# A change to a kernel

A Trainium2 kernel in Tile for eight cores. Each change is traced through the code before it is run; then its result is given, and at the end why.

## The inputs

From the reference program:

~~~python
kernel_name = 'mk_conv_attn_hybrid_d2_conv_nhwc1024_r4_87fbb2'
~~~

The reference program's inputs, by name, type and shape, before any split over the cores:

~~~text
x: bfloat16 [1, 32, 32, 256]
L0_conv_gate_w: bfloat16 [256, 8]
L0_conv_w1: bfloat16 [8, 256, 1024]
L0_conv_w3: bfloat16 [8, 256, 1024]
L0_conv_w2: bfloat16 [8, 1024, 256]
L1_attn_Wqkv: bfloat16 [256, 768]
L1_attn_bqkv: bfloat16 [768]
L1_attn_Wo: bfloat16 [256, 256]
L1_attn_bo: bfloat16 [256]
L1_ffn_router_w: bfloat16 [8, 256]
L1_ffn_w1: bfloat16 [256, 4096]
L1_ffn_w2: bfloat16 [4096, 256]
~~~

## The kernel

This version passes the check below.

~~~python
import contextlib
import ml_dtypes
import numpy as np
import concourse.bass as bass
from concourse import mybir
BF = mybir.dt.bfloat16
F32 = mybir.dt.float32
I32 = mybir.dt.int32
AF = mybir.ActivationFunctionType
ALU = mybir.AluOpType
AX = mybir.AxisListType
G8 = [list(range(8))]
CORES = ("core_a", "core_b", "hbm")
def input_shard_spec():
    return {
        "L0_conv_w1": (CORES, None, None),
        "L0_conv_w3": (CORES, None, None),
        "L0_conv_w2": (CORES, None, None),
    }
def kernel(tc, ins, outs):
    nc = tc.nc
    out = outs[0]
    x_d = ins["x"].rearrange("z s b f -> (z s b) f")
    out_d = out.rearrange("z s b f -> (z s b) f")
    tab = np.zeros((8, 128, 34), ml_dtypes.bfloat16)
    p = np.arange(128)[:, None]
    c = np.arange(16)[None, :]
    for r in range(8):
        tab[r, :, :16] = 8 * (p % 16) + p // 16 <= 8 * c + r
        tab[r, :, 16 + r] = 1.0
        tab[r, :, 24:25] = 16 * (p % 8) + p // 8
        tab[r, :, 25] = r
        tab[r, :, 26:] = np.kron(np.eye(8), np.ones((16, 1)))
    tab_d = nc.inline_tensor(tab, name="ranktab")
    with contextlib.ExitStack() as ctx:
        ctx.enter_context(tc.manual_schedule())
        wp = ctx.enter_context(tc.tile_pool(name="wp", bufs=1))
        sp = ctx.enter_context(tc.tile_pool(name="sp", bufs=4))
        pm = ctx.enter_context(tc.tile_pool(name="pm", bufs=2, space=bass.MemoryType.PSUM))
        first = contextlib.ExitStack()
        pw = first.enter_context(tc.tile_pool(name="pw", bufs=1, space=bass.MemoryType.PSUM))
        pg = first.enter_context(tc.tile_pool(name="pg", bufs=5, space=bass.MemoryType.PSUM))
        dr = ctx.enter_context(tc.tile_pool(name="dr", bufs=1, space=bass.MemoryType.DRAM))
        def T(shape, dt, name):
            return wp.tile(shape, dt, name=name)
        def PG(dt=F32, cols=512):
            return pg.tile([128, cols], dt, name="pG", tag="pG")
        def PM(dt=F32, cols=512):
            return pm.tile([128, cols], dt, name="pM", tag="pM")
        pwt = pw.tile([128, 512], F32, name="pW")
        def warm(src, n, cols=512, dst=None):
            dst = pwt if dst is None else dst
            for _ in range(n):
                nc.tensor.matmul(dst[:, 0:cols], src[:, 0:128], src[:, 0:cols], start=True, stop=True)
        ident = T([128, 128], BF, "ident")
        nc.vector.memset(ident[:], 1.0)
        zer = T([128, 512], BF, "zer")
        nc.vector.memset(zer[:], 0.0)
        ones = T([128, 128], BF, "ones")
        nc.vector.memset(ones[:], 1.0)
        s1 = T([128, 9], F32, "s1")
        nc.vector.memset(s1[:, 6:8], 0.0)
        nc.vector.memset(s1[:, 8:9], 256e-5)
        mhalf = T([128, 2], F32, "mhalf")
        nc.vector.memset(mhalf[:], -0.5)
        gav = T([128, 128], BF, "gav")
        nc.vector.memset(gav[:], 2.0 ** -13)
        pmone = T([128, 2], BF, "pmone")
        nc.vector.memset(pmone[:, 0:1], 1.0)
        nc.vector.memset(pmone[:, 1:2], -1.0)
        epsr = T([1, 3, 6], BF, "epsr")
        nc.vector.memset(epsr[:], 0.0)
        left = np.float32(1e-5)
        for i in range(3):
            part = ml_dtypes.bfloat16(left)
            left = left - np.float32(part)
            nc.vector.memset(epsr[:, i, 2:6:3], float(part))
        nc.gpsimd.affine_select(out=ident[:], in_=ident[:], pattern=[[-1, 128]], compare_op=ALU.is_equal, fill=0.0,
                                base=0, channel_multiplier=1)
        tri = T([128, 128], BF, "tri")
        nc.gpsimd.affine_select(out=tri[:], in_=ones[:], pattern=[[1, 128]], compare_op=ALU.is_gt, fill=0.0,
                                base=0, channel_multiplier=-1)
        iol = T([128, 256], BF, "iol")
        nc.gpsimd.iota(iol[:], [[1, 256]], base=1, channel_multiplier=0, allow_small_or_imprecise_dtypes=True)
        ior = T([128, 256], BF, "ior")
        nc.gpsimd.iota(ior[:], [[-1, 256]], base=256, channel_multiplier=0, allow_small_or_imprecise_dtypes=True)
        sidx = T([128, 4], F32, "sidx")
        nc.gpsimd.iota(sidx[:, 0:2], [[128, 2]], base=1, channel_multiplier=1, allow_small_or_imprecise_dtypes=True)
        nc.gpsimd.iota(sidx[:, 2:4], [[-128, 2]], base=256, channel_multiplier=-1, allow_small_or_imprecise_dtypes=True)
        nc.gpsimd.affine_select(out=gav[:], in_=gav[:], pattern=[[-8, 16], [0, 8]], compare_op=ALU.is_ge, fill=0.0,
                                base=0, channel_multiplier=1)
        nc.gpsimd.affine_select(out=gav[:], in_=gav[:], pattern=[[8, 16], [0, 8]], compare_op=ALU.is_ge, fill=0.0,
                                base=7, channel_multiplier=-1)
        xh = [T([128, 4, 256], BF, f"xh{h}") for h in range(2)]
        xt = [xh[q // 2][:, 2 * (q % 2):2 * (q % 2) + 2, :] for q in range(4)]
        xv = x_d.rearrange("(j m r) f -> m j (r f)", j=8, r=8)
        nc.sync.dma_start(out=xh[0][:].rearrange("p r f -> p (r f)"), in_=xv[:, :, 0:1024])
        nc.scalar.dma_start(out=xh[1][:].rearrange("p r f -> p (r f)"), in_=xv[:, :, 1024:2048])
        w1 = T([128, 2, 1024], BF, "w1")
        w3 = T([128, 2, 1024], BF, "w3")
        w2 = T([128, 8, 256], BF, "w2")
        pid = nc.sync.partition_id()
        rt = T([128, 34], BF, "rt")
        nc.sync.dma_start(out=rt[:], in_=tab_d[bass.ds(pid, 1)].rearrange("o p c -> (o p) c"))
        gw = T([128, 2, 9], BF, "gw")
        nc.scalar.dma_start(out=gw[:, :, 0:8], in_=ins["L0_conv_gate_w"].rearrange("(k p) e -> p k e", p=128))
        nc.scalar.preload_act_table(AF.Silu)
        nc.scalar.dma_start(out=w1[:], in_=ins["L0_conv_w1"].rearrange("e (k p) f -> p (e k) f", p=128))
        nc.sync.dma_start(out=w3[:], in_=ins["L0_conv_w3"].rearrange("e (k p) f -> p (e k) f", p=128))
        nc.sync.dma_start(out=w2[:], in_=ins["L0_conv_w2"].rearrange("e (k p) f -> p (e k) f", p=128))
        xo = T([128, 256], BF, "xo")
        nc.sync.dma_start(
            out=xo[:],
            in_=x_d.rearrange("(j m r) f -> r m j f", j=8, r=8)[bass.ds(pid, 1)].rearrange("o m j f -> (o m) j f"))
        wqkv = T([128, 2, 768], BF, "wqkv")
        nc.sync.dma_start(out=wqkv[:], in_=ins["L1_attn_Wqkv"].rearrange("(k p) f -> p k f", p=128))
        bqk = T([128, 6], BF, "bqk")
        nc.sync.dma_start(out=bqk[:], in_=ins["L1_attn_bqkv"].rearrange("(k p) -> p k", p=128))
        hmx = T([128, 8, 128], BF, "hmx")
        bo_row = T([1, 256], BF, "bo_row")
        nc.sync.dma_start(out=bo_row[:], in_=ins["L1_attn_bo"].rearrange("(o f) -> o f", o=1))
        wo = T([128, 2, 256], BF, "wo")
        nc.sync.dma_start(out=wo[:], in_=ins["L1_attn_Wo"].rearrange("(k p) f -> p k f", p=128))
        rw = T([8, 256], BF, "rw")
        nc.sync.dma_start(out=rw[:], in_=ins["L1_ffn_router_w"][:, :])
        f1 = T([128, 2, 4096], BF, "f1")
        f1v = ins["L1_ffn_w1"].rearrange("(k p) f -> p k f", p=128)
        f2 = T([128, 32, 256], BF, "f2")
        f2v = ins["L1_ffn_w2"].rearrange("(k p) f -> p k f", p=128)
        def load_f1(e0, e1):
            nc.sync.dma_start(out=f1[:, :, 512 * e0:512 * e1], in_=f1v[:, :, 512 * e0:512 * e1])
        def load_f2(e0, e1):
            nc.sync.dma_start(out=f2[:, 4 * e0:4 * e1, :], in_=f2v[:, 4 * e0:4 * e1, :])
        load_f1(0, 2)
        load_f2(0, 2)
        warm(zer, 5)
        xps = [PG(BF, 1024) for _ in range(3)]
        flipped = {(0, 0): (0, 0), (0, 1): (0, 512), (0, 2): (1, 0), (0, 3): (1, 256),
                   (1, 0): (0, 256), (1, 1): (2, 0), (1, 2): (2, 256), (1, 3): (2, 512)}
        xn = [[T([128, 256], BF, "xn00"), T([128, 256], BF, "xn01"), T([128, 512], BF, "xn02")],
              [T([128, 256], BF, "xn10"), T([128, 768], BF, "xn11")]]
        def xnorm(k, r, nr):
            if r < 2:
                return xn[k][0][:, 128 * r:128 * (r + nr)]
            if k == 1:
                return xn[1][1][:, 128 * r - 256:128 * (r + nr) - 256]
            if r < 4:
                return xn[0][1][:, 128 * r - 256:128 * (r + nr) - 256]
            return xn[0][2][:, 128 * r - 512:128 * (r + nr) - 512]
        sums = PM()
        nc.tensor.matmul(sums[:, 0:6], zer[0:1, 0:128], zer[0:1, 0:6], start=True, stop=False, skip_group_check=True)
        gps = PM()
        for i in range(3):
            nc.tensor.matmul(gps[:, 0:6], ones[0:1, :], epsr[:, i, :], start=(i == 0), stop=False, skip_group_check=True)
        sq = [T([128, 2, 256], BF, f"sq{q}") for q in range(4)]
        turns = [(q, k, r) for q in range(4) for k in range(2) for r in range(2)]
        def flip(n):
            for q, k, r in turns[:n]:
                i, o = flipped[k, q]
                nc.tensor.transpose(xps[i][:, o + 128 * r:o + 128 * r + 128], xt[q][:, r, 128 * k:128 * k + 128], ident[:])
            del turns[:n]
        def sumup(q, i):
            src = (xt[q], sq[q])[i]
            for k in range(2):
                for r in range(2):
                    nc.tensor.matmul(sums[:, 3 * k + 2 * i:3 * k + i + 2], src[:, r, 128 * k:128 * k + 128], pmone[:, 0:2 - i],
                                     start=False, stop=(q == 3 and i == 1 and r == 1), skip_group_check=True)
        for q in range(4):
            if q < 3:
                nc.vector.tensor_tensor(sq[q][:], xt[q], xt[q], ALU.mult)
            else:
                nc.scalar.activation(sq[q][:], xt[q], AF.Square)
        sumup(0, 0)
        sumup(1, 0)
        flip(2)
        sumup(0, 1)
        flip(2)
        sumup(1, 1)
        sumup(2, 0)
        sumup(3, 0)
        sumup(2, 1)
        sumup(3, 1)
        flip(5)
        mv = [T([128, 6], BF, f"mv{i}") for i in range(2)]
        nc.vector.tensor_copy(mv[0][:], sums[:, 0:6])
        nc.vector.tensor_tensor(mv[1][:], sums[:, 0:6], mv[0][:], ALU.subtract)
        for i in range(2):
            nc.tensor.matmul(gps[:, 0:6], gav[:], mv[i][:], start=False, stop=(i == 1), skip_group_check=True)
        flip(7)
        warm(zer, 3)
        gs = T([128, 6], F32, "gs")
        nc.vector.tensor_copy(gs[:], gps[:, 0:6])
        gv = T([128, 2], F32, "gv")
        nc.vector.tensor_tensor(gv[:], gs[:, 0:6:3], gs[:, 1:6:3], ALU.mult)
        nc.vector.tensor_tensor(gv[:], gv[:], gs[:, 2:6:3], ALU.add)
        gwm = T([128, 2, 8], BF, "gwm")
        nc.vector.tensor_tensor(gwm[:], gw[:, :, 0:8], rt[:, 16:24].unsqueeze(1).broadcast_to((128, 2, 8)), ALU.mult)
        gwf = T([128, 2], F32, "gwf")
        nc.vector.tensor_reduce(gwf[:], gwm[:], AX.X, ALU.add)
        nc.vector.tensor_copy(gw[:, :, 8], gwf[:])
        grs = T([128, 2], F32, "grs")
        nc.gpsimd.tensor_tensor(grs[:], gv[:], mhalf[:], ALU.pow)
        gnb = T([128, 2], F32, "gnb")
        nc.gpsimd.tensor_tensor(gnb[:], gs[:, 1:6:3], grs[:], ALU.mult)
        for k, dst, src in ((0, xn[0][0], xps[0][:, 0:256]), (1, xn[1][0], xps[0][:, 256:512]),
                            (0, xn[0][1], xps[0][:, 512:768]), (0, xn[0][2], xps[1][:, 0:512])):
            nc.vector.tensor_scalar(dst[:], src, gs[:, 3 * k:3 * k + 1], grs[:, k:k + 1], ALU.subtract, ALU.mult)
        nc.scalar.activation(xn[1][1][:], xps[2][:, 0:768], AF.Identity, bias=gnb[:, 1:2], scale=grs[:, 1:2])
        snd = T([128, 8, 256], BF, "snd")
        ew = T([128, 8], F32, "ew")
        def glu_f(f, rhs, n, hT, pool=False):
            if n <= 256:
                ps = PG()
                pa, pb = ps[:, 0:n], ps[:, 256:256 + n]
            else:
                pa, pb = PG()[:, 0:n], PG()[:, 0:n]
            for w, o in ((w1, pa), (w3, pb)):
                for k in range(2):
                    nc.tensor.matmul(o, w[:, k, 128 * f:128 * f + 128], rhs(k), start=(k == 0), stop=(k == 1))
            sl = sp.tile([128, 512], BF, name="sl", tag="sl")
            nc.scalar.activation(sl[:, 0:n], pa, AF.Silu)
            if pool:
                h3 = sp.tile([128, 256], BF, name="h3", tag="h3")
                nc.scalar.copy(h3[:, 0:n], pb)
                nc.gpsimd.tensor_tensor(hT[:, f, 0:n], sl[:, 0:n], h3[:, 0:n], ALU.mult)
            return sl, pb, n, hT, f, pool
        def glu_m(t):
            sl, pb, n, hT, f, pool = t
            if not pool:
                nc.vector.tensor_tensor(hT[:, f, 0:n], sl[:, 0:n], pb, ALU.mult)
        def scaled(dst, ps, r, i):
            if i % 2 == 0:
                nc.vector.tensor_scalar(dst, ps, ew[:, r:r + 1], None, ALU.mult)
            else:
                nc.scalar.activation(dst, ps, AF.Copy, scale=ew[:, r:r + 1])
        def down(pss, hT, fs):
            for i, ps in enumerate(pss):
                for f in fs:
                    nc.tensor.matmul(ps[:, 0:256], hT[:, f, 128 * i:128 * i + 128], w2[:, f, :], start=(f == 0), stop=(f == 7))
        hT0 = T([128, 8, 256], BF, "hT0")
        rhs0 = lambda k: xnorm(k, 0, 2)
        g = [glu_f(f, rhs0, 256, hT0) for f in range(1)]
        lg = PM()
        for r in range(8):
            for k in range(2):
                nc.tensor.matmul(lg[:, 9 * r:9 * r + 9], xnorm(k, r, 1), gw[:, k, :], start=(k == 0), stop=(k == 1))
        g += [glu_f(f, rhs0, 256, hT0, f == 2) for f in range(1, 3)]
        lall = lg[:, 0:72].rearrange("p (r e) -> p r e", e=9)
        m1 = T([128, 8], F32, "m1")
        nc.vector.tensor_reduce(m1[:], lall[:, :, 0:8], AX.X, ALU.max)
        l2 = T([128, 8, 8], F32, "l2")
        nc.vector.tensor_tensor(l2[:], lall[:, :, 0:8], m1[:].unsqueeze(2).broadcast_to((128, 8, 8)), ALU.is_ge)
        nc.vector.scalar_tensor_tensor(l2[:], l2[:], -1e30, lall[:, :, 0:8], ALU.mult, ALU.add)
        m2 = T([128, 8], F32, "m2")
        nc.vector.tensor_reduce(m2[:], l2[:], AX.X, ALU.max)
        sel = T([128, 8], BF, "sel")
        nc.vector.tensor_tensor(sel[:], lall[:, :, 8], m2[:], ALU.is_ge)
        g += [glu_f(f, rhs0, 256, hT0, f == 2) for f in range(3, 4)]
        sps = PM()
        nc.tensor.matmul(sps[:, 0:6], tri[:], sel[:, 2:8], start=True, stop=False)
        for a, o in ((0, 1), (0, 2), (1, 2), (5, 4), (5, 3), (4, 3)):
            nc.tensor.matmul(sps[:, o:o + 1], ones[:], sel[:, 2 + a:3 + a], start=False, stop=((a, o) == (4, 3)))
        nc.tensor.matmul(sps[:, 8:14], ones[:], sel[:, 2:8], start=True, stop=True)
        g += [glu_f(f, rhs0, 256, hT0, True) for f in range(4, 5)]
        glu_m(g[0])
        glu_m(g[1])
        c1 = T([128, 8], F32, "c1")
        nc.vector.tensor_tensor(c1[:], lall[:, :, 8], m1[:], ALU.is_ge)
        q = T([128, 6], F32, "q")
        nc.vector.scalar_tensor_tensor(q[:], sps[:, 0:6], 1.0, sel[:, 2:8], ALU.add, ALU.mult)
        qb = T([128, 6], BF, "qb")
        nc.gpsimd.tensor_copy(qb[:], q[:])
        qd = dr.tile([6, 128], BF, name="qd")
        nc.sync.dma_start(out=qd[:].rearrange("o p -> p o"), in_=qb[:])
        load_f1(2, 6)
        qrow = T([128, 6, 128], BF, "qrow")
        nc.sync.dma_start(out=qrow[:].rearrange("s o p -> s (o p)"),
                          in_=qd[:].rearrange("o p -> (o p)").unsqueeze(0).broadcast_to((128, 768)))
        load_f2(2, 6)
        S = T([128, 2, 4, 128], BF, "S")
        for t, o in ((0, 0), (0, 1), (0, 2), (0, 3), (1, 0), (1, 1), (1, 2), (1, 3)):
            r = o + 2 * t
            nc.vector.tensor_scalar(S[:, t, o, :], (iol if r < 3 else ior)[:, 128 * t:128 * t + 128], q[:, r:r + 1], None, ALU.is_equal)
            if o % 2 == 1:
                f = 2 + (4 * t + o) // 2
                if f < 5:
                    glu_m(g[f])
                else:
                    g.append(glu_f(f, rhs0, 256, hT0))
                    glu_m(g[f])
        for f in (6, 7):
            g.append(glu_f(f, rhs0, 256, hT0, f == 6))
            glu_m(g[f])
        d = T([128, 8], F32, "d")
        nc.gpsimd.tensor_tensor(d[:], m1[:], m2[:], ALU.subtract)
        th = T([128, 8], F32, "th")
        nc.scalar.activation(th[:], d[:], AF.Tanh, scale=0.5)
        nc.gpsimd.tensor_tensor(c1[:], c1[:], th[:], ALU.mult)
        c2 = T([128, 8], F32, "c2")
        nc.gpsimd.tensor_scalar(c2[:], th[:], -0.5, 0.5, ALU.mult, ALU.add)
        nc.gpsimd.tensor_tensor(c2[:], c2[:], sel[:], ALU.mult)
        nc.gpsimd.tensor_tensor(ew[:], c1[:], c2[:], ALU.add)
        nc.gpsimd.tensor_copy(hmx[:], rt[:, 26:34].unsqueeze(2).broadcast_to((128, 8, 128)))
        PT = T([128, 8, 16, 128], BF, "PT")
        for j in range(1, 8):
            nc.gpsimd.memset(PT[:, j].rearrange("p h (m q) -> p h m q", q=8)[:, :, :, 0:j], 0.0)
        cn = T([128, 4], F32, "cn")
        nc.vector.tensor_reduce(cn[:, 0:1], sps[:, 8:14], AX.X, ALU.add)
        nc.vector.tensor_reduce(cn[:, 1:3], sps[:, 8:16].rearrange("p (a b) -> p a b", a=2)[:, :, 0:2], AX.X, ALU.add)
        nc.vector.tensor_reduce(cn[:, 3:4], cn[:, 1:3], AX.X, ALU.max)
        cnt = T([128, 1], I32, "cnt")
        nc.vector.scalar_tensor_tensor(cnt[:], cn[:, 3:4], 2.0, cn[:, 0:1], ALU.mult, ALU.max)
        xsp = [PG(), PG()]
        for k in range(2):
            for t in range(2):
                for o in range(4):
                    r = 2 + o + 2 * t
                    nc.tensor.matmul(xsp[k][:, 128 * t:128 * t + 128], xt[r // 2][:, r % 2, 128 * k:128 * k + 128],
                                     S[:, t, o, :], start=(o == 0), stop=(o == 3))
        xs = T([128, 2, 256], BF, "xs")
        nc.scalar.activation(xs[:, 0, :], xsp[0][:, 0:256], AF.Identity, bias=gnb[:, 0:1], scale=grs[:, 0:1])
        nc.vector.tensor_scalar(xs[:, 1, :], xsp[1][:, 0:256], gs[:, 3:4], grs[:, 1:2], ALU.subtract, ALU.mult)
        dp0 = PM()
        down([dp0], hT0, range(8))
        hT1 = T([128, 8, 256], BF, "hT1")
        rhs1 = lambda k: xs[:, k, :]
        ST = T([128, 2, 4, 128], BF, "ST")
        for f in range(8):
            t = glu_f(f, rhs1, 256, hT1)
            if f == 0:
                scaled(snd[:, 0, :], dp0[:, 0:256], 0, 0)
            glu_m(t)
        for t, o0, o1 in ((0, 0, 3), (0, 3, 4), (1, 0, 1), (1, 1, 4)):
            c = t + 2 * int(o0 + 2 * t >= 3)
            nc.vector.tensor_scalar(ST[:, t, o0:o1, :], qrow[:, o0 + 2 * t:o1 + 2 * t, :], sidx[:, c:c + 1], None, ALU.is_equal)
        dps = [PM(), PM()]
        down(dps, hT1, range(7))
        down(dps, hT1, (7,))
        dp1 = PG()
        for f in range(8):
            nc.tensor.matmul(dp1[:, 0:256], hT0[:, f, 128:256], w2[:, f, :], start=(f == 0), stop=(f == 7))
        ys = T([128, 2, 256], BF, "ys")
        nc.scalar.copy(ys[:, 0, :], dps[0][:, 0:256])
        nc.vector.tensor_copy(ys[:, 1, :], dps[1][:, 0:256])
        scaled(snd[:, 1, :], dp1[:, 0:256], 1, 1)
        for i, r in enumerate((2, 3, 6, 7, 4, 5)):
            ps = PM() if i in (2, 3) else PG()
            ts = [t for t in range(2) if 0 <= r - 2 - 2 * t < 4]
            for t in ts:
                nc.tensor.matmul(ps[:, 0:256], ST[:, t, r - 2 - 2 * t, :], ys[:, t, :], start=(t == ts[0]), stop=(t == ts[-1]))
            scaled(snd[:, r, :], ps[:, 0:256], r, i)
        cv = nc.values_load(cnt[0:1, 0:1], skip_runtime_bounds_check_because="only compared with a constant")
        with tc.If(cv > 256, preferred_fallthrough_block=False):
            hT2 = T([128, 8, 512], BF, "hT2")
            for r0, nr in ((4, 4), (2, 2)):
                for f in range(8):
                    rhs = lambda k: xnorm(k, r0, nr)
                    glu_m(glu_f(f, rhs, 128 * nr, hT2))
                for i in range(nr):
                    ps = PM()
                    for f in range(8):
                        nc.tensor.matmul(ps[:, 0:256], hT2[:, f, 128 * i:128 * i + 128], w2[:, f, :], start=(f == 0), stop=(f == 7))
                    scaled(snd[:, r0 + i, :], ps[:, 0:256], r0 + i, i)
        rcv = T([128, 8, 256], BF, "rcv")
        with tc.collective(replica_groups=G8, shared_outs=[rcv[:]], sems=1) as cc:
            inc = cc.remote_dma_broadcast_einops(rcv[:], snd[:], remote_sem=cc.sems[0], rearrange="R p S f -> S p R f")
            cc.wait_inc(cc.sems[0], inc, acquire=[rcv[:]])
        first.close()
        pg = ctx.enter_context(tc.tile_pool(name="pq", bufs=3, space=bass.MemoryType.PSUM))
        def PQ(dt=F32, cols=1024):
            return pg.tile([128, cols], dt, name="pQ", tag="pQ")
        def busy(n):
            warm(zer, n, dst=PQ())
        rps = PM(BF, 1024)
        for k in range(2):
            nc.tensor.transpose(rps[:, 8 * k:8 * k + 8], rw[:, 128 * k:128 * k + 128], ident[0:8, 0:8])
        rwT = T([128, 2, 8], BF, "rwT")
        nc.vector.tensor_copy(rwT[:].rearrange("p k e -> p (k e)"), rps[:, 0:16])
        bps = PQ()
        for k in range(2):
            nc.tensor.matmul(bps[0:1, 0:256], bqk[:, 4 + k:5 + k], wo[:, k, :], start=(k == 0), stop=False)
        nc.tensor.matmul(bps[0:1, 0:256], ones[0:1, 0:1], bo_row[:], start=False, stop=True)
        brow = T([1, 256], F32, "brow")
        nc.scalar.copy(brow[:], bps[0:1, 0:256])
        brows = [T([1, 256], BF, f"brow{i}") for i in range(2)]
        nc.gpsimd.tensor_copy(brows[0][:], brow[:])
        nc.gpsimd.tensor_tensor(brows[1][:], brow[:], brows[0][:], ALU.subtract)
        nc.scalar.preload_act_table(AF.Exp)
        bqf = T([128, 6], F32, "bqf")
        nc.vector.tensor_copy(bqf[:], bqk[:])
        mbias = T([128, 16], BF, "mbias")
        nc.vector.tensor_scalar(mbias[:], rt[:, 0:16], -1.0, 1e30, ALU.add, ALU.mult)
        busy(6)
        def flip2(dst, src, by):
            ps = [PQ(), PQ()]
            for k in range(2):
                nc.tensor.matmul(ps[k][:, 0:128], src[:, 128 * k:128 * k + 128], by[:], start=True, stop=True)
            nc.vector.tensor_copy(dst[:, 0, :], ps[0][:, 0:128])
            nc.scalar.copy(dst[:, 1, :], ps[1][:, 0:128])
        tps = PM()
        nc.tensor.matmul(tps[:, 0:256], ident[:], xo[:], start=True, stop=False)
        for r in range(8):
            nc.tensor.matmul(tps[:, 0:256], ident[:], rcv[:, r, :], start=False, stop=(r == 7))
        nc.vector.bn_stats(out=s1[:, 0:6], in_=tps[:, 0:256])
        v1 = T([128, 2], F32, "v1")
        nc.vector.bn_aggr(out=v1[:], in_=s1[:])
        rs1b = T([128, 1], BF, "rs1b")
        nc.gpsimd.tensor_tensor(rs1b[:], v1[:, 1:2], mhalf[:, 0:1], ALU.pow)
        rs1 = T([128, 1], F32, "rs1")
        nc.gpsimd.tensor_copy(rs1[:], rs1b[:])
        xc1 = T([128, 256], BF, "xc1")
        nc.vector.tensor_scalar(xc1[:], tps[:, 0:256], v1[:, 0:1], None, ALU.subtract)
        busy(3)
        xcT = T([128, 2, 128], BF, "xcT")
        cps = [PQ(BF, 2048), PQ(BF, 2048)]
        for k in range(2):
            nc.tensor.transpose(cps[k][:, 0:128], xc1[:, 128 * k:128 * k + 128], ident[:])
        nc.scalar.copy(xcT[:, 0, :], cps[0][:, 0:128])
        nc.vector.tensor_copy(xcT[:, 1, :], cps[1][:, 0:128])
        KT = [T([128, 128], BF, f"KT{m}") for m in range(2)]
        QT = T([128, 2, 128], BF, "QT")
        QB = T([128, 2, 8, 128], BF, "QB")
        Vs = T([128, 16, 17], BF, "Vs")
        nc.gpsimd.memset(Vs[:, :, 16:17], 1.0)
        KA = [T([128, 8, 128], BF, f"KA{m}") for m in range(2)]
        VA = T([128, 8, 272], BF, "VA")
        sps1 = PQ()
        nc.tensor.matmul(sps1[:, 0:128], rs1b[:].broadcast_to((128, 128)), ident[:], start=True, stop=True)
        kps = PM()
        k1q = PQ()
        def qkv(dst, off, n, tokens_first=False):
            for k in range(2):
                w = wqkv[:, k, off:off + n]
                nc.tensor.matmul(dst, *((xcT[:, k, :], w) if tokens_first else (w, xcT[:, k, :])), start=(k == 0), stop=(k == 1))
        qkv(kps[:, 0:128], 256, 128)
        qkv(k1q[:, 0:128], 0, 128)
        qkv(k1q[:, 128:256], 384, 128)
        qkv(k1q[:, 256:384], 128, 128)
        vps = PQ()
        qkv(vps[:, 0:256], 512, 256, True)
        busy(4)
        qs = T([128, 2, 128], BF, "qs")
        def finish_q(m):
            nc.vector.tensor_tensor(qs[:, m, :], k1q[:, 256 * m:256 * m + 128], rsb[:], ALU.mult)
            nc.vector.tensor_scalar(QT[:, m, :], qs[:, m, :], bqf[:, m:m + 1], None, ALU.add)
            nc.vector.tensor_tensor(QB[:, m], QT[:, m, :].unsqueeze(1).broadcast_to((128, 8, 128)), hmx[:], ALU.mult)
        rsb = T([128, 128], F32, "rsb")
        nc.vector.tensor_copy(rsb[:], sps1[:, 0:128])
        nc.vector.tensor_tensor(KT[0][:], kps[:, 0:128], rsb[:], ALU.mult)
        finish_q(0)
        nc.vector.tensor_tensor(KT[1][:], k1q[:, 128:256], rsb[:], ALU.mult)
        finish_q(1)
        nc.scalar.activation(Vs[:, :, 0:16], vps[:, 0:256].rearrange("p (h d) -> p h d", h=16), AF.Copy, scale=rs1[:])
        with tc.collective(replica_groups=G8, shared_outs=[KA[0][:], KA[1][:], VA[:]], sems=3) as cc:
            i0 = cc.remote_dma_broadcast_einops(KA[0][:], KT[0][:], remote_sem=cc.sems[0], repeat="R p f -> S p R f")
            i2 = cc.remote_dma_broadcast_einops(
                VA[:], Vs[:].rearrange("p h d -> p (h d)"), remote_sem=cc.sems[2],
                repeat="R (m j) f -> S (R m) j f", sizes={"m": 16})
            i1 = cc.remote_dma_broadcast_einops(KA[1][:], KT[1][:], remote_sem=cc.sems[1], repeat="R p f -> S p R f")
            cc.wait_inc(cc.sems[0], i0, acquire=[KA[0][:]])
            cc.wait_inc(cc.sems[2], i2, acquire=[VA[:]])
            cc.wait_inc(cc.sems[1], i1, acquire=[KA[1][:]])
        t1 = T([128, 256], F32, "t1")
        nc.scalar.copy(t1[:], tps[:, 0:256])
        t1s = [T([128, 256], BF, f"t1{i}") for i in range(2)]
        nc.gpsimd.tensor_copy(t1s[0][:], t1[:])
        nc.gpsimd.tensor_tensor(t1s[1][:], t1[:], t1s[0][:], ALU.subtract)
        nc.gpsimd.memset(f1[:, 0, 3072:3074], 0.0)
        nc.gpsimd.memset(f2[:, 24, 0:2], 0.0)
        load_f1(6, 8)
        load_f2(6, 8)
        KAv = [KA[m][:].rearrange("p r (m j) -> p j (r m)", j=8) for m in range(2)]
        QBv = QB[:].rearrange("p k h (m j) -> p k h m j", j=8)
        PTv = PT[:].rearrange("p j h (m q) -> p j h m q", q=8)
        rec = T([128, 16], F32, "rec")
        On = T([128, 256], BF, "On")
        OT = T([128, 2, 128], BF, "OT")
        ok = T([128, 16], BF, "ok")
        okn = T([1, 1], I32, "okn")
        t2T = T([128, 2, 128], BF, "t2T")
        def attention(negmax=None):
            bank = [PM(), PM()]
            acc = [bank[0][:, 0:136], bank[1][:, 256:392]]
            aps = bank[1][:, 0:256]
            turned = [bank[0][:, 256:384], bank[0][:, 384:512]]
            for m in range(2):
                nc.tensor.matmul(acc[m], ones[0:1, :], zer[0:1, 0:136], start=True, stop=False, skip_group_check=True)
            def residual():
                for i in range(2):
                    nc.tensor.matmul(aps, ident[:], t1s[i][:], start=(i == 0), stop=False, skip_group_check=True)
                for i in range(2):
                    nc.tensor.matmul(aps, ones[0:1, :], brows[i][:], start=False, stop=False, skip_group_check=True)
            def heads_done(m):
                ov = acc[m].rearrange("p (h d) -> p h d", h=8)
                h = slice(8 * m, 8 * m + 8)
                nc.vector.reciprocal(rec[:, h], ov[:, :, 16])
                nc.vector.tensor_tensor(On[:, 128 * m:128 * m + 128].rearrange("p (h d) -> p h d", h=8), ov[:, :, 0:16],
                                        rec[:, h].unsqueeze(2).broadcast_to((128, 8, 16)), ALU.mult)
            def project(m):
                nc.tensor.matmul(turned[m], On[:, 128 * m:128 * m + 128], ident[:], start=True, stop=True, skip_group_check=True)
                if m == 0:
                    nc.vector.tensor_copy(OT[:, m, :], turned[m])
                else:
                    nc.scalar.copy(OT[:, m, :], turned[m])
            def accumulate(m):
                nc.tensor.matmul(aps, OT[:, m, :], wo[:, m, :], start=False, stop=(m == 1), skip_group_check=True)
            def scores(dst, j, m, h0, nh, fresh, masked):
                nc.tensor.matmul(dst, KAv[m][:, j, :], QBv[:, m, h0:h0 + nh, :, j:8], start=fresh,
                                 stop=not masked and negmax is None, skip_group_check=True)
                if negmax is not None:
                    nc.tensor.matmul(dst, ones[0:16, :],
                                     negmax[:, 8 * m + h0:8 * m + h0 + nh, :].rearrange("p h (m q) -> p h m q", q=8)[:, :, :, j:8],
                                     start=False, stop=not masked, skip_group_check=True)
                if masked:
                    nc.tensor.matmul(dst.rearrange("p (h m q) -> p h m q", h=nh, m=16)[:, :, :, 0], ident[:],
                                     mbias[:].unsqueeze(1).broadcast_to((128, nh, 16)), start=False, stop=True, skip_group_check=True)
            def probs(js, m, masked):
                ps = PQ()
                at = {}
                for j in js:
                    W = 16 * (8 - j)
                    if j < 4:
                        for b in range(2):
                            scores(ps[:, 512 * b:512 * b + 4 * W], j, m, 4 * b, 4, True, masked)
                    else:
                        at[j] = {4: 0, 5: 512, 6: 0, 7: 256}[j]
                        scores(ps[:, at[j]:at[j] + 8 * W], j, m, 0, 8, j != 7, masked)
                for j in js:
                    W = 16 * (8 - j)
                    dst = PTv[:, j, 8 * m:8 * m + 8, :, j:8]
                    if j < 4:
                        dst = dst.rearrange("p (b h) m q -> p b (h m) q", b=2)
                        src = ps[:].rearrange("p (b c) -> p b c", b=2)[:, :, 0:4 * W].rearrange("p b (c q) -> p b c q", q=8 - j)
                    else:
                        dst = dst.rearrange("p h m q -> p (h m) q")
                        src = ps[:, at[j]:at[j] + 8 * W].rearrange("p (c q) -> p c q", q=8 - j)
                    nc.scalar.activation(dst, src, AF.Exp, scale=1.0 / 16)
            def band(js, m):
                for j in js:
                    at = PTv[:, j, 8 * m:8 * m + 8, :, j]
                    nc.vector.tensor_tensor(at, at, rt[:, 0:16].unsqueeze(1).broadcast_to((128, 8, 16)), ALU.mult)
            def values(js, m, last):
                for j in js:
                    for h in range(8 * m, 8 * m + 8):
                        nc.tensor.matmul(acc[m][:, 17 * (h - 8 * m):17 * (h - 8 * m) + 17], PT[:, j, h, :], VA[:, j, 17 * h:17 * h + 17], start=False,
                                         stop=last, skip_group_check=True)
            steps = [(js, 0) for js in ((6, 7), (0,), (1,), (2,), (3,), (4, 5))] + [(js, 1) for js in ((0,), (1,), (2,), (6, 7), (4, 5), (3,))]
            lag = 3
            for i, (js, m) in enumerate(steps):
                masked = negmax is not None or i == len(steps) - 1
                probs(js, m, masked)
                if i == 2:
                    residual()
                if i == 10:
                    project(0)
                if i >= lag:
                    values(*steps[i - lag], i - lag == 5)
                if i == 8:
                    heads_done(0)
                if not masked:
                    band(js, m)
            for i in range(len(steps) - lag, len(steps)):
                values(*steps[i], i == len(steps) - 1)
            heads_done(1)
            if negmax is None:
                busy(2)
            project(1)
            accumulate(0)
            if negmax is None:
                busy(1)
            accumulate(1)
            return aps
        def normed(aps, check):
            if check:
                big = T([128, 16], F32, "big")
                nc.vector.tensor_scalar(big[:], rec[:], 1e20, None, ALU.is_le)
                nc.vector.scalar_tensor_tensor(ok[:], rec[:], 1e-30, big[:], ALU.is_ge, ALU.mult)
                cps = PQ()
                nc.tensor.matmul(cps[0:1, 0:16], ones[:, 0:1], ok[:], start=True, stop=True)
                busy(6)
            m = T([128, 2], F32, "mt" + str(int(check)))
            nc.vector.bn_stats(out=s1[:, 0:6], in_=aps)
            nc.vector.bn_aggr(out=m[:], in_=s1[:])
            rs = T([128, 1], F32, "rst" + str(int(check)))
            nc.gpsimd.tensor_tensor(rs[:], m[:, 1:2], mhalf[:, 0:1], ALU.pow)
            xc = T([128, 256], BF, "xct" + str(int(check)))
            nc.vector.tensor_scalar(xc[:], aps, m[:, 0:1], None, ALU.subtract)
            if check:
                with nc.allow_low_precision("a count"):
                    nc.vector.tensor_reduce(okn[:], cps[0:1, 0:16], AX.X, ALU.add)
            dg = T([128, 128], BF, "dgt" + str(int(check)))
            nc.vector.tensor_scalar(dg[:], ident[:], rs[:], None, ALU.mult)
            flip2(t2T, xc, dg)
            nc.scalar.copy(t2[:], aps)
        t2 = T([128, 256], F32, "t2")
        aps = attention()
        nc.scalar.preload_act_table(AF.Gelu)
        normed(aps, True)
        fin = T([128, 256], BF, "fin")
        def ffn(tag):
            T_ = lambda shape, dt, name: T(shape, dt, name + tag)
            gate = T_([128, 8], F32, "gate")
            acc = T_([128, 256], F32, "acc")
            def up(e):
                ps = PQ()
                for f in range(4):
                    for k in range(2):
                        col = 512 * e + 128 * f
                        nc.tensor.matmul(ps[:, 128 * f:128 * f + 128], f1[:, k, col:col + 128], t2T[:, k, :], start=(k == 0), stop=(k == 1))
                ge = sp.tile([128, 512], BF, name="ge")
                nc.scalar.activation(ge[:], ps[:, 0:512], AF.Gelu)
                return ge
            def dn(e, ge):
                ps = [(PM()[:, 0:256], 0, 256)] if e < 7 else [(PQ()[:, 0:128], o, 128) for o in (0, 128)]
                for p, o, n in ps:
                    for f in range(4):
                        nc.tensor.matmul(p, ge[:, 128 * f:128 * f + 128], f2[:, 4 * e + f, o:o + n], start=(f == 0), stop=(f == 3))
                    nc.vector.scalar_tensor_tensor(
                        (fin if e == 7 else acc)[:, o:o + n], p, gate[:, e:e + 1], (t2 if e == 0 else acc)[:, o:o + n], ALU.mult, ALU.add)
            l2ps = PQ()
            for k in range(2):
                nc.tensor.matmul(l2ps[:, 0:8], t2T[:, k, :], rwT[:, k, :], start=(k == 0), stop=(k == 1))
            lr = T_([128, 8], F32, "lr")
            nc.vector.tensor_copy(lr[:], l2ps[:, 0:8])
            srt = T_([128, 8], F32, "srt")
            nc.vector.max(srt[:], lr[:])
            dd = T_([128, 1], F32, "dd")
            nc.vector.tensor_tensor(dd[:], srt[:, 0:1], srt[:, 1:2], ALU.subtract)
            th2 = T_([128, 1], F32, "th2")
            nc.scalar.activation(th2[:], dd[:], AF.Tanh, scale=0.5)
            wlo = T_([128, 1], F32, "wlo")
            nc.vector.tensor_scalar(wlo[:], th2[:], -0.5, 0.5, ALU.mult, ALU.add)
            g1 = T_([128, 8], F32, "g1")
            nc.vector.tensor_scalar(g1[:], lr[:], srt[:, 0:1], th2[:], ALU.is_ge, ALU.mult)
            nc.vector.tensor_scalar(gate[:], lr[:], srt[:, 1:2], wlo[:], ALU.is_ge, ALU.mult)
            nc.vector.tensor_tensor(gate[:], gate[:], g1[:], ALU.add)
            ges = [up(0), up(1)]
            for e in range(8):
                if e < 6:
                    ges.append(up(e + 2))
                dn(e, ges[e])
        good = nc.values_load(okn[0:1, 0:1], skip_runtime_bounds_check_because="only compared with a constant")
        with tc.If(good < 2048, preferred_fallthrough_block=False) as unsafe:
            tq = T([128, 1], F32, "tq")
            nc.vector.scalar_tensor_tensor(tq[:], rt[:, 24:25], 8.0, rt[:, 25:26], ALU.mult, ALU.add)
            tk = T([128, 1024], F32, "tk")
            nc.gpsimd.iota(tk[:].rearrange("p (r m j) -> p r m j", r=8, m=16), [[1, 8], [8, 16], [128, 8]], base=0, channel_multiplier=0,
                           allow_small_or_imprecise_dtypes=True)
            nc.vector.tensor_scalar(tk[:], tk[:], tq[:], -1e30, ALU.is_gt, ALU.mult)
            mx = T([128, 16], F32, "mx")
            sc = T([128, 1024], F32, "sc")
            for h in range(16):
                ps = PQ()
                for b in range(2):
                    nc.tensor.matmul(ps[:, 512 * b:512 * b + 512], QB[:, h // 8, h % 8, :],
                                     KA[h // 8][:, 4 * b:4 * b + 4, :], start=True, stop=True)
                nc.vector.tensor_tensor(sc[:], ps[:], tk[:], ALU.add)
                nc.vector.tensor_reduce(mx[:, h:h + 1], sc[:], AX.X, ALU.max)
            mxb = T([128, 16], BF, "mxb")
            nc.vector.tensor_scalar(mxb[:], mx[:], -1.0, None, ALU.mult)
            ps = PM(BF, 1024)
            nc.tensor.transpose(ps[0:16, 0:128], mxb[:], ident[:])
            mxT = T([16, 128], BF, "mxT")
            nc.vector.tensor_copy(mxT[:], ps[0:16, 0:128])
            negmax = T([16, 16, 128], BF, "negmax")
            nc.vector.tensor_tensor(negmax[:], mxT[:].unsqueeze(1).broadcast_to((16, 16, 128)),
                                    ident[0:16, 0:16].unsqueeze(2).broadcast_to((16, 16, 128)), ALU.mult)
            normed(attention(negmax), False)
            ffn("m")
        with unsafe.Else():
            ffn("")
        fa = T([128, 8, 256], BF, "fa")
        rows = [slice(0, 48), slice(48, 96), slice(96, 128)]
        pieces = [(rows[0], slice(0, 128)), (rows[0], slice(128, 256)), (rows[1], slice(0, 256)), (rows[2], slice(0, 256))]
        with tc.collective(replica_groups=G8, shared_outs=[fa[:]], sems=4) as cc:
            incs = [cc.remote_dma_broadcast_einops(fa[p, :, c], fin[p, c], remote_sem=s, repeat="R p f -> S p R f")
                    for (p, c), s in zip(pieces, cc.sems)]
            for (p, c), s, i in zip(pieces, cc.sems, incs):
                cc.wait_inc(s, i, acquire=[fa[p, :, c]])
        ovw = out_d.rearrange("(j m r) f -> m j (r f)", j=8, r=8)
        for h, q in zip(rows, (nc.sync, nc.scalar, nc.sync)):
            q.dma_start(out=ovw[h.start // 8:h.stop // 8], in_=fa[h].rearrange("p r f -> p (r f)"))
~~~

## The check

Each version is built for the chip and then run in the instruction-level simulator with its race detector on. The run must end, and the outputs must be finite and agree with the reference within bounds. A version can fail by a data race, a semaphore race, a deadlock, NaN or inf, wrong values, a read of memory that it has not written, or a refusal by the build. The simulator fills memory that was never written with NaN and refuses most reads of bytes that still belong to an earlier tile. Tile gives a tile its slot at its first write; tiles of one tag take their slots in the order in which the code first writes them, while other ready work may be reordered; a deadlock over slots is found when the kernel is built.

## Change 1, to the kernel above

~~~diff
--- before.py
+++ after.py
@@ -514,53 +514,56 @@
                 if masked:
                     nc.tensor.matmul(dst.rearrange("p (h m q) -> p h m q", h=nh, m=16)[:, :, :, 0], ident[:],
                                      mbias[:].unsqueeze(1).broadcast_to((128, nh, 16)), start=False, stop=True, skip_group_check=True)
-            def probs(js, m, masked):
+            def probs(js, ms, masked):
                 ps = PQ()
-                at = {}
+                place = {4: (0, 512), 5: (0, 512), 6: (0, 256), 7: (512, 128)}
                 for j in js:
                     W = 16 * (8 - j)
                     if j < 4:
                         for b in range(2):
-                            scores(ps[:, 512 * b:512 * b + 4 * W], j, m, 4 * b, 4, True, masked)
+                            scores(ps[:, 512 * b:512 * b + 4 * W], j, ms[0], 4 * b, 4, True, masked)
                     else:
-                        at[j] = {4: 0, 5: 512, 6: 0, 7: 256}[j]
-                        scores(ps[:, at[j]:at[j] + 8 * W], j, m, 0, 8, j != 7, masked)
+                        for m in ms:
+                            o = place[j][0] + place[j][1] * m
+                            scores(ps[:, o:o + 8 * W], j, m, 0, 8, m == 0 or j < 6, masked)
                 for j in js:
-                    W = 16 * (8 - j)
-                    dst = PTv[:, j, 8 * m:8 * m + 8, :, j:8]
-                    if j < 4:
-                        dst = dst.rearrange("p (b h) m q -> p b (h m) q", b=2)
-                        src = ps[:].rearrange("p (b c) -> p b c", b=2)[:, :, 0:4 * W].rearrange("p b (c q) -> p b c q", q=8 - j)
-                    else:
-                        dst = dst.rearrange("p h m q -> p (h m) q")
-                        src = ps[:, at[j]:at[j] + 8 * W].rearrange("p (c q) -> p c q", q=8 - j)
-                    nc.scalar.activation(dst, src, AF.Exp, scale=1.0 / 16)
-            def band(js, m):
+                    at, apart = place.get(j, (0, 512))
+                    n, heads = (64, slice(8 * ms[0], 8 * ms[0] + 8)) if j < 4 else (128, slice(0, 16))
+                    nc.scalar.activation(
+                        PTv[:, j, heads, :, j:8].rearrange("p (b h) m q -> p b (h m) q", b=2),
+                        ps[:, at:at + 2 * apart].rearrange("p (b c) -> p b c", b=2)[:, :, 0:n * (8 - j)].rearrange(
+                            "p b (c q) -> p b c q", q=8 - j),
+                        AF.Exp, scale=1.0 / 16)
+            def band(js, ms):
                 for j in js:
-                    at = PTv[:, j, 8 * m:8 * m + 8, :, j]
-                    nc.vector.tensor_tensor(at, at, rt[:, 0:16].unsqueeze(1).broadcast_to((128, 8, 16)), ALU.mult)
-            def values(js, m, last):
-                for j in js:
-                    for h in range(8 * m, 8 * m + 8):
-                        nc.tensor.matmul(acc[m][:, 17 * (h - 8 * m):17 * (h - 8 * m) + 17], PT[:, j, h, :], VA[:, j, 17 * h:17 * h + 17], start=False,
-                                         stop=last, skip_group_check=True)
-            steps = [(js, 0) for js in ((6, 7), (0,), (1,), (2,), (3,), (4, 5))] + [(js, 1) for js in ((0,), (1,), (2,), (6, 7), (4, 5), (3,))]
-            lag = 3
-            for i, (js, m) in enumerate(steps):
+                    n = 8 * len(ms)
+                    at = PTv[:, j, 8 * ms[0]:8 * ms[0] + n, :, j]
+                    nc.vector.tensor_tensor(at, at, rt[:, 0:16].unsqueeze(1).broadcast_to((128, n, 16)), ALU.mult)
+            def values(*parts, last=False):
+                for js, m in parts:
+                    for j in js:
+                        for h in range(8 * m, 8 * m + 8):
+                            nc.tensor.matmul(acc[m][:, 17 * (h - 8 * m):17 * (h - 8 * m) + 17], PT[:, j, h, :], VA[:, j, 17 * h:17 * h + 17],
+                                             start=False, stop=last, skip_group_check=True)
+            both = (0, 1)
+            steps = [((3,), (0,)), ((0,), (0,)), ((1,), (0,)), ((2,), (0,)), ((4,), both), ((5,), both), ((6, 7), both),
+                     ((0,), (1,)), ((1,), (1,)), ((2,), (1,)), ((3,), (1,))]
+            after = {3: [((3,), 0)], 4: [((0,), 0)], 5: [((1,), 0)], 6: [((2,), 0)], 7: [((4,), 0)], 8: [((5,), 0)], 9: [((6, 7), 0)]}
+            for i, (js, ms) in enumerate(steps):
                 masked = negmax is not None or i == len(steps) - 1
-                probs(js, m, masked)
+                probs(js, ms, masked)
                 if i == 2:
                     residual()
-                if i == 10:
-                    project(0)
-                if i >= lag:
-                    values(*steps[i - lag], i - lag == 5)
-                if i == 8:
+                values(*after.get(i, ()), last=i == 9)
+                if i == 9:
                     heads_done(0)
+                    values(((4,), 1), ((5,), 1))
                 if not masked:
-                    band(js, m)
-            for i in range(len(steps) - lag, len(steps)):
-                values(*steps[i], i == len(steps) - 1)
+                    band(js, ms)
+            values(((6, 7), 1), ((0,), 1))
+            project(0)
+            values(((1,), 1), ((2,), 1))
+            values(((3,), 1), last=True)
             heads_done(1)
             if negmax is None:
                 busy(2)
~~~

### Trace

1. The diff, hunk by hunk.
- `probs(js, ms, masked)`: takes a tuple of halves; a `place` table gives column offsets inside the two-bank `pQ` tile.
- `scores` calls for j ≥ 4: loop over both halves, with the start flag `m == 0 or j < 6`.
- Exp activation: one form for all j, reading `ps[:, at:at + 2 * apart]` and writing 8 or 16 heads of PT.
- `band`: 8 or 16 heads per instruction.
- `values(*parts, last=False)`: takes several (js, m) pairs, writing `acc[m]` in the `pM` banks.
- `steps`, `after`, loop and tail: 11 steps instead of 12, an explicit table of value products, and `project(0)` moved into the tail.

2. Does each score block fit one bank? `PQ()` is [128, 1024] F32, two banks, with the border at column 512.
- j=4: W=64, 8W=512; m=0 takes 0:512 and m=1 takes 512:1024.
- j=5: W=48, 8W=384; 0:384 and 512:896.
- j=6: W=32, 8W=256; offsets 0 + 256·m give 0:256 and 256:512.
- j=7: W=16, 8W=128; offsets 512 + 128·m give 512:640 and 640:768.
- j=0, unchanged: 4W=512 per bank.

No block crosses column 512, and none overlaps another in the same tile.

3. Are the start flags right where two blocks share a bank? For step ((6, 7), both) the PE order is j=6 m=0 (start), j=6 m=1 (no start), j=7 m=0 (start), j=7 m=1 (no start). The Trainium skill's PSUM page says that a first_mm matmul clears the bits of the whole 2 KiB bank, and that a matmul without it overwrites where the bit is clear. After j=6 m=0, bits are set only on columns 0:256, so m=1 overwrites 256:512 whatever the slot held. In the other bank, j=7 m=0 clears everything and sets 512:640, and m=1 then overwrites 640:768. Had m=1 carried a start, later additions to m=0 could have suffered, but it does not. For j=4 and 5 the halves lie in different banks and both start.

4. Does the negmax path hold? There each block gets the score, then the negmax product, then the mask, all before the next block. For j=6 m=1 the score matmul sets its bits, and the two following matmuls with `start=False` add. The m=0 block is complete before m=1 begins, and no start in that bank comes after it. The sums hold.

5. Do the activation's shapes agree?
- j=3, ms=(0,): `place.get` gives (0, 512), n=64. The source is [128, 2, 512] cut to 0:320, split to c=64, q=5. The destination has 8 heads as b=2, h=4, so (h m)=64, q=5.
- j=4: n=128; cut 0:512, c=128, q=4. Destination: 16 heads, b=2, h=8, (h m)=128, q=4.
- j=6: source 0:512, b=2, c=256, q=2 giving c=128; it matches.
- j=7: source 512:768, b=2, 128 columns, q=1; destination [128, 2, 128, 1].

Merging h with m needs 16·8 = 128, which is PT's head stride. For j ≥ 4, index b walks halves in the source and heads 0–7 or 8–15 in the destination, which is the order the scores used. All the columns read were written: j=5 skips 384:512 and 896:1024 through the cut. ScalarE may read PSUM and write bf16 to SBUF.

6. Does `band` cover the diagonal? For both halves `n` = 16, so `at` is [128, 16, 16] and the broadcast of `rt[:, 0:16]` has the same shape. For a single m=1, the heads are 8:16. Only the last step, i=10, ((3,), (1,)), is masked in the first attention, and it skips band. `probs` received `masked=True` there, so the mask comes from `mbias`.

7. Is each PT block made before use, and used once? m=0: j=3 made at 0, used at 3; j=0: 1, 4; j=1: 2, 5; j=2: 3, 6; j=4: 4, 7; j=5: 5, 8; j=6,7: 6, 9. That is all eight, with `last` at 9. m=1: j=4,5 made at 4 and 5, used at 9; j=6,7 (step 6) and j=0 (step 7) in the tail, then j=1, j=2, j=3 (steps 8, 9, 10). Also eight, with `last` on j=3. Each band is written before the value products of its block, so Tile's tracking gives the dependency. The entries q < j come from the earlier gpsimd memset.

At i=0 to 2 `after.get(i, ())` yields an empty call, which unpacks to no matmul. A value such as `[((3,), 0)]` unpacks to one pair, so `for js, m in parts` is well formed.

8. Could `residual()` destroy acc[1]? `aps` and `acc[1]` share `bank[1]`, and the residual's first matmul has `start=(i == 0)`, which clears the whole bank's bits. It is issued at i=2; the first acc[1] product is at i=9. Until then acc[1] holds only the zero product, so the first product overwrites a zero. In each head's 17 columns the later j add. The residual sum in `aps` has different columns and sees no later start in that bank: `accumulate` uses `start=False`.

9. Could `project` destroy acc[0]? `turned` lies in `bank[0]`, and its start clears bits there. `project(0)` now follows the i=9 `last=True` products and `heads_done(0)`, after which nothing adds to acc[0]. Bits are cleared, not data. `heads_done(0)` reading `bank[0]` against the PE write of `turned[0]` is a same-bank pair that Tile serializes. The acc[1] products after `heads_done(0)` are in `bank[1]`, which VectorE is not reading then. `project(1)` comes after the copy of `turned[0]`, ordered the same way.

10. Slots and arrival. Each `probs` takes one `pQ` slot of three, read by Exp without needing a later PE product, so no cycle arises. `bank` still takes the two `pM` slots once. Step 4 now needs KA[1] and `QB[:, 1]` earlier than before; QB is written by `finish_q(1)`, and KA[1] is acquired by `cc.wait_inc(cc.sems[1], i1, ...)`, above attention. The send depends on KT[1], not on scores. No semaphore is altered.

11. No fault was found. The riskiest new access is the start-free write of j=6 m=1 and j=7 m=1 into a shared bank, closed by `m == 0 or j < 6`, which gives each bank exactly one start, ahead of its second block. What remains is an unseen builder limit on the wider patterns, whose ranks match the earlier j < 4 form. The forecast is a pass.

Verdict before the run: it passes the check (chance of passing: 92 in 100).

### Result

The version passed the check.

## Why change 1 passed

A near version deadlocked:

~~~text
concourse.bass_interp.DeadlockException: Deadlock detected!
Core 0, ins I-801, BassTilePoolBoundary (release boundary of pool pw) from kernel.py::368 deadlocked waiting for instruction I-979, InstMatmult from kernel.py::54 to complete in instruction I-801
Core 0, ins I-801, BassTilePoolBoundary (release boundary of pool pw) from kernel.py::368 deadlocked waiting for instruction I-995, InstMatmult from kernel.py::54 to complete in instruction I-801
Core 0, ins I-802, BassTilePoolBoundary (alloc boundary of pool pq) from kernel.py::369 deadlocked waiting for instruction I-801, BassTilePoolBoundary (release boundary of pool pw) from kernel.py::368 to complete in instruction I-802
[cut]
~~~

From that version to this one (the hunks that bear on the fault; 10 others are left out):

~~~diff
--- before.py
+++ after.py
@@ -564,16 +555,14 @@
                 if i == 2:
                     residual()
-                if i == 10:
-                    project(0)
-                if i >= lag:
-                    values(*steps[i - lag], i == lag + 6)
-                if i == lag + 6:
+                values(*after.get(i, ()), last=i == 9)
+                if i == 9:
                     heads_done(0)
+                    values(((4,), 1), ((5,), 1))
                 if not masked:
                     band(js, ms)
-                if negmax is None and 4 <= i < 7:
-                    warm(zer, 1)
-            for i in range(len(steps) - lag, len(steps)):
-                values(*steps[i], i == len(steps) - 1)
+            values(((6, 7), 1), ((0,), 1))
+            project(0)
+            values(((1,), 1), ((2,), 1))
+            values(((3,), 1), last=True)
             heads_done(1)
             if negmax is None:
~~~

The change could break most easily where two halves share a bank: j = 6 fills 0:256 and 256:512, j = 7 fills 512:640 and 640:768. The flag `m == 0 or j < 6` gives each bank one start, before its second block. By the PSUM page of the Trainium skill, a first_mm clears the whole bank's bits, and a later matmul without it overwrites where the bit is clear.

The near version shows a different danger in the same loop: `if negmax is None and 4 <= i < 7:` called `warm(zer, 1)`. With no `dst`, `warm` writes `pwt`, a tile of pool `pw`, which `first.close()` had already released; the `pq` pool opens after it. The message states the rule: the release boundary of `pw` (I-801) waits for matmuls I-979 and I-995 from `kernel.py::54`, the matmul line of `warm`, and the `pq` alloc boundary (I-802) waits for I-801. Those matmuls follow score matmuls that write `pQ` tiles of `pq`, so the ring likely closes there; the message is cut before that edge.

In this version the call is gone, and every filler after `first.close()` goes through `busy`, whose `dst=PQ()` is a live tile.

On a chip. No chip run of this version is shown, and a pass in the simulator leaves that open.

The trace in hindsight. Step 3 decided it, with steps 2 and 4: recounted, the last blocks of j = 4, 5, 6 and 7 end at 1024, 896, 512 and 768, none crosses column 512, and each shared bank has one start. Step 8 holds too: `residual()` starts at i = 2 and the first acc[1] product comes at i = 9. The conclusions of the steps hold, but one aside in step 3 does not: as step 4 says, the m = 0 block is complete before m = 1 begins, so a start on m = 1 would have cleared bits that no later addition uses. Step 10 cleared the slots through `pQ` and `pM` and did not ask whether any filler still writes a tile of the closed `pw`; the printed code has none after `first.close()`. Step 11's "unseen builder limit" was a guess, and the pass settles it for the builder and simulator. The negmax path of step 4 sits in the arm `good < 2048`; whether the check's inputs entered it is not shown.

To carry over. When score blocks of two halves are packed into one PSUM bank, check that each bank gets a start before its other blocks, and no later start while an earlier block there is still adding. When filler matmuls are added to a loop, check that their default destination belongs to a pool not yet closed.
